# A change to a kernel

A Trainium2 kernel in raw Bass. Each change is traced through the code before it is run; then its result is given, and at the end why.

## The inputs

From the reference program:

~~~python
kernel_name = 'mk_conv_attn_hybrid_d2_conv_nchw512_r2_e72106'
~~~

The reference program's inputs, by name, type and shape:

~~~text
x: float32 [4, 256, 32, 32]
L0_conv_wq: float32 [32, 256]
L0_conv_bq: float32 [32]
L0_conv_wk: float32 [32, 256]
L0_conv_bk: float32 [32]
L0_conv_wv: float32 [256, 256]
L0_conv_bv: float32 [256]
L0_conv_gamma: float32 [1]
L1_attn_W1: float32 [256, 256]
L1_attn_W2: float32 [256, 256]
L1_attn_bias: float32 [256]
L1_ffn_expert_sel: float32 [32, 256]
L1_ffn_keys: float32 [32, 256, 64]
L1_ffn_values: float32 [32, 64, 256]
~~~

## The kernel

This version passes the check below. Parts that the changes do not touch are left out, as marked.

~~~python
import concourse.bass as bass
from concourse import mybir
from contextlib import ExitStack
F32 = mybir.dt.float32
F32R = mybir.dt.float32r
BF16 = mybir.dt.bfloat16
I32 = mybir.dt.int32
U32 = mybir.dt.uint32
ALU = mybir.AluOpType
ACT = mybir.ActivationFunctionType
AX = mybir.AxisListType
P = 128
B, C, H, W = 4, 256, 32, 32
HW = H * W
N = B * HW
TB = HW // P
NT = N // P
CH = C // P
QK = C // 8
WT = P // H
KB = W // WT
REACH = 32
NE, HID = 32, 64
CAP = N + P
ROW = C + 4
ID, WEIGHT, MEAN = C, C + 1, C + 2
HALF = P // 2
SLOT_TILES = (2 * N // HALF + NE) // 2
MIN_FULL = (2 * N - NE * (P - 1)) // P
GROUP = 4
NB = 4
XB = 8
EARLY = 3
SUMS = 4
SUM_ROWS = 8
TAIL_ROWS = 6
IN_PLACE = N - TAIL_ROWS * P
BLK = 8
LN_EPS = 1e-5
PB = NE * (HALF // BLK) // P
PR = NE * BLK // P
FILL_WARM = 6
DRAIN_WARM = 3
PLAN_WARM = 8
FIRST_WARM = 9
WARM = 14
PADROW = 2 * N
S_AV, S_TURN, S_MIX, S_NORM2, S_ROUTE, S_POS, S_SEND = 1, 2, 3, 4, 5, 6, 7
LAST = S_SEND
RB = 5
Q_STEP, K_STEP = 2, 3
def attention_moe(nc, x_cm, x_tok, wqk4, bqk4, wvT, bv, gamma, w1, w2, bias, selT, keys, values, out):
    slots_d = nc.dram_tensor("slot_rows", [NE * CAP + P, ROW], F32, kind="Internal").ap()
    with ExitStack() as ctx:
        def sb(name, shape, dt=F32):
            return ctx.enter_context(nc.sbuf_tensor(name, shape, dt))
        def ps(name, shape, dt=F32):
            return ctx.enter_context(nc.psum_tensor(name, shape, dt))
        def sem(name):
            return ctx.enter_context(nc.semaphore(name))
        wqk = sb("wqk", [P, CH, 5 * QK])
        bqk = sb("bqk", [4 * QK, 2])
        wv = sb("wv", [P, CH, C])
        gbv = sb("gbv", [P, C])
        gam = sb("gam", [P, 1])
        w12_hi = sb("w12_hi", [P, CH, 2, C], F32R)
        w12_lo = sb("w12_lo", [P, CH, 2, C], F32R)
        biasb = sb("biasb", [P, C])
        sels = sb("sels", [P, CH, NE])
        keys_s = sb("keys_s", [P, CH, NE, HID])
        values_s = sb("values_s", [P, NE, C])
        ident = sb("ident", [P, P])
        band = sb("band", [P, 2 * P])
        band_r = sb("band_r", [P, 2 * P], F32R)
        upper = sb("upper", [P, P], BF16)
        ones_b = sb("ones_b", [P, P], BF16)
# ... lines 77 to 83 left out
        out_ids = sb("out_ids", [P, NT, 2])
        pad_rows = sb("pad_rows", [P, BLK, ROW])
        half_neg = sb("half_neg", [P, 1])
        xc_or_xin = sb("xc_or_xin", [P, max(2 * CH * HW, NB * GROUP * ROW)])
        xc = xc_or_xin[:, 0:2 * CH * HW].rearrange("p (b a n) -> p b a n", b=2, a=CH)
        q_s = sb("q_s", [P, 2, TB, H])
        k_s = sb("k_s", [P, 2, WT, KB, W])
        k_once = sb("k_once", [P, KB * W])
        vT = sb("vT", [P, 2, KB, C])
        xt = sb("xt", [P, 4, C])
        prob = sb("prob", [P, 2, KB * WT, W])
        gmax = sb("gmax", [P, 2, WT * KB])
        gsum = sb("gsum", [P, 2, WT * KB])
        ginv = sb("ginv", [P, 2, WT * KB])
        t1 = sb("t1", [P, 3, C])
        t1b = sb("t1b", [P, 3, C])
        squares = sb("squares", [P, C])
        eps_col = sb("eps_col", [P, 1])
        mv1 = sb("mv1", [P, 2, 2])
        rstd1 = sb("rstd1", [P, 2, 3])
        u1 = sb("u1", [P, 2, C])
        uT_hi = sb("uT_hi", [P, 2, CH, P], F32R)
        uT_lo = sb("uT_lo", [P, 2, CH, P], F32R)
        z_hi = sb("z_hi", [P, 3, C], F32R)
        z_lo = sb("z_lo", [P, 3, C], F32R)
        t2 = sb("t2", [P, NT, C])
        w12 = t2[:, NT - 2 * CH:].rearrange("p (s a) n -> p s a n", s=2)
        w12_as = t2[:, NT - 2 * CH:].rearrange("p (s a) n -> p a s n", s=2)
        mv2 = sb("mv2", [P, 2, 2])
        rstd2 = sb("rstd2", [P, 2, 3])
        rows = sb("rows", [P, RB, 2, ROW])
        u2T = sb("u2T", [P, 2, CH, P])
        ex = sb("ex", [P, 2, NE])
        ex1 = sb("ex1", [P, 2, NE])
        sig = sb("sig", [P, 2, NE])
        top = sb("top", [P, 4, 8])
        topi = sb("topi", [P, 2, 8], U32)
        hot = sb("hot", [P, 2, 2, NE])
        hotb = sb("hotb", [P, 2, NE], BF16)
        seen = sb("seen", [P, NE], BF16)
        spot = sb("spot", [P, 2, NE])
        picked = sb("picked", [P, 2, 2, NE])
        slot = sb("slot", [P, RB, 2], I32)
        full_i = sb("full_i", [P, NE], I32)
        lists = sb("lists", [P, 3, NE])
        rest = sb("rest", [P, NE])
        tiles_i = sb("tiles_i", [P, NE], I32)
        tiles_f = sb("tiles_f", [P, NE])
        plan_f = t1b.rearrange("p b n -> p (b n)")
        drow = plan_f[:, 0:3 * NE]
        plan_x = xt.rearrange("p b n -> p (b n)")
# ... lines 135 to 177 left out
        X = ps("X", [P, 2048])
        bank = [X[:, i * 512:(i + 1) * 512] for i in range(4)] + [ps(f"bank{i}", [P, 512])[:, :] for i in range(4, 8)]
        E = X.rearrange("p (w c) -> p w c", w=WT)[:, :, 0:KB * W]
# ... lines 181 to 186 left out
        v_p = bank[7][:, C:2 * C]
        first_k_p, first_q_p = [bank[4], bank[5]], bank[6][:, 0:TB * H]
        first_v_p = [bank[i][:, C:2 * C] for i in (7, 4, 5, 6)]
        BEFORE_E, BEFORE_SUM, BEFORE_E1 = 1, 3, 4
        cnt_p = bank[4][:, 0:NE]
        sched_p = bank[7][0:4, 0:P]
        T_p = [bank[q].rearrange("p (k a n) -> p k a n", k=2, a=CH) for q in range(2)]
        H_two = [bank[2 + b].rearrange("p (w k n) -> p w k n", w=GROUP // 2, k=2) for b in range(2)]
        H_half = [bank[2 + b].rearrange("p (k n) -> p k n", k=GROUP) for b in range(2)]
        Y_p = [[bank[i + side].rearrange("p (k n) -> p k n", k=GROUP // 2) for side in range(2)] for i in (6, 4)]
        ld_wqk, ld_bqk, ld_first = sem("ld_wqk"), sem("ld_bqk"), [sem(f"ld_first{c}") for c in range(2)]
        ld_wv, ld_wmix, ld_bcast, ld_keys = sem("ld_wv"), sem("ld_wmix"), sem("ld_bcast"), sem("ld_keys")
        ld_xc = [sem(f"ld_xc{i}") for i in range(2)]
        ld_xt = [sem(f"ld_xt{i}") for i in range(4)]
        pick_step, next_step, spare_done, warm_ready = sem("pick_step"), sem("next_step"), sem("spare_done"), sem("warm_ready")
        const_raw, const_done, gbv_done = sem("const_raw"), sem("const_done"), sem("gbv_done")
        k_spread = sem("k_spread")
        q_mm, k_mm, q_out, k_out, v_mm, v_out = sem("q_mm"), sem("k_mm"), sem("q_out"), sem("k_out"), sem("v_mm"), sem("v_out")
        e_mm, max_done, centred, exp_done = sem("e_mm"), sem("max_done"), sem("centred"), sem("exp_done")
        sum_done, inv_done, prob_done, av_mm = sem("sum_done"), sem("inv_done"), sem("prob_done"), sem("av_mm")
        t1_done, mv1_done, ve1_done = sem("t1_done"), sem("mv1_done"), sem("ve1_done")
        rstd1_done, u1_done, t1b_done = sem("rstd1_done"), sem("u1_done"), sem("t1b_done")
        w_hi_done, w_lo_done, uT_hi_done = sem("w_hi_done"), sem("w_lo_done"), sem("uT_hi_done")
        uT_mm, uT_lo_done, hz_mm, h_mm, t2_done = sem("uT_mm"), sem("uT_lo_done"), sem("hz_mm"), sem("h_mm"), sem("t2_done")
        band_done, z_hi_done, z_lo_done = sem("band_done"), sem("z_hi_done"), sem("z_lo_done")
        mv2_done, ve2_done, rstd2_done = sem("mv2_done"), sem("ve2_done"), sem("rstd2_done")
        u2_done, u2_copied, u2T_mm, u2T_out = sem("u2_done"), sem("u2_copied"), sem("u2T_mm"), sem("u2T_out")
        lg_mm, ex_done, ex1_done, sig_done = sem("lg_mm"), sem("ex_done"), sem("ex1_done"), sem("sig_done")
        top_done, topi_done, hot_done = sem("top_done"), sem("topi_done"), sem("hot_done")
        hotb_done, pos_mm, seen_done, spot_done = sem("hotb_done"), sem("pos_mm"), sem("seen_done"), sem("spot_done")
        picked_done, slot_done, cols_done = sem("picked_done"), sem("slot_done"), sem("cols_done")
        scattered = [sem(f"scattered{i}") for i in range(RB)]
        cnt_mm, plan, padr_done = sem("cnt_mm"), sem("plan"), sem("padr_done")
        sched_done, sched_mm, sched_out = sem("sched_done"), sem("sched_mm"), sem("sched_out")
        ld_rows = [sem(f"ld_rows{i}") for i in range(XB)]
        nmr1_done, nmr2_done, pads_done = sem("nmr1_done"), sem("nmr2_done"), sem("pads_done")
        mean_done, rebuilt = sem("mean_done"), sem("rebuilt")
        zeroed = sem("zeroed")
        cols_out, T_mm, T_out, H_mm, hid_out = sem("cols_out"), sem("T_mm"), sem("T_out"), sem("H_mm"), sem("hid_out")
        keys_out, values_out, Y_mm, y_out = sem("keys_out"), sem("values_out"), sem("Y_mm"), sem("y_out")
        y_sent = [sem(f"y_sent{i}") for i in range(NB)]
        stored = sem("stored")
        ld_tail, tail_added, tail_stored = [sem(f"ld_tail{r}") for r in range(2)], sem("tail_added"), sem("tail_stored")
        def after(eng, s, n):
            if n > 0:
                eng.wait_ge(s, n)
        def loaded(eng, regs, words, largest):
            eng.reg_load(regs, words)
            return [eng.snap(r, min_val=0, max_val=largest) for r in regs]
        GROUPS = SLOT_TILES // GROUP
        NO_PAD_GROUPS = MIN_FULL // GROUP
        WHOLE_GROUPS = (2 * N - NE * HALF) // P // GROUP
        def parts(n):
            return 1 if n < WHOLE_GROUPS else 2
        def rows_loaded(n):
            return 16 * GROUP * sum(parts(m) for m in range(n % XB, n + 1, XB))
        def row_buffer(n):
            return xin[:, n % XB] if n % XB < NB else xin_far[:, n % XB - NB]
        def tail_rows(r):
            return out[r * N + IN_PLACE:(r + 1) * N, :].rearrange("(p k) e -> p (k e)", k=TAIL_ROWS)
        def tail_half(i):
            return slice(i * TAIL_ROWS * C // 2, (i + 1) * TAIL_ROWS * C // 2)
        def sent_before(n):
            return 16 * GROUP * (n // NB)
        def side_of(k):
            return slice((k % 2) * HID, (k % 2 + 1) * HID)
        def entries(what, n):
            at = n * 2 * GROUP
            part = 2 * what + at // P
            return sched_i[part:part + 1, at % P:at % P + 2 * GROUP]
        def proj_work(s):
            b, j = s // TB + 1, s % TB
            return (b, j) if s >= 0 and b < B else None
        def k_made(b):
            return 2 + b
        def tile(s, lag):
            return s - lag if 0 <= s - lag < NT else None
        def tiles(s, lag):
            if lag not in (S_MIX, S_NORM2, S_ROUTE):
                return [s - lag] if 0 <= s - lag < NT else []
            if s - lag == NT - 2:
                return [NT - 2, NT - 1]
            return [s - lag] if 0 <= s - lag < NT - 2 else []
        def hz_at(t):
            return bank[1 + t % 2] if t >= NT - 2 else hz_p
        def u2T_at(t):
            return bank[3][:, 0:C].rearrange("p (a n) -> p a n", a=CH) if t == NT - 1 else t2_p
        def pos_at():
            return bank[0][:, C:C + NE]
        def h_at(t):
            return hz_at(t)[:, 0:C]
        def z_at(t):
            return hz_at(t)[:, C:2 * C]
        def xc_loads(b):
            return 16 * (b // 2 + b % 2)
        def v_no(b, j):
            return b * KB + j
        def v_at(b, j):
            return bank[4][:, C:2 * C] if (b, j) == (1, 0) else v_p
        block = ctx.enter_context(nc.Block())
        @block.sync
        def _(sp):
            half = "(a p) n -> p a n"
            sp.dma_start(wqk[:, :, :], wqk4.rearrange(half, p=P)).then_inc(ld_wqk, 16)
            for c in range(2):
                sp.dma_start(xc[:, 0, :, c * HW // 2:(c + 1) * HW // 2],
                             x_cm[:, c * HW // 2:(c + 1) * HW // 2].rearrange(half, p=P)).then_inc(ld_first[c], 16)
            sp.dma_start(bqk[:, :], bqk4).then_inc(ld_bqk, 16)
            sp.dma_start(wv[:, :, :], wvT.rearrange(half, p=P)).then_inc(ld_wv, 16)
            sp.dma_start(gbv[:, :], bv.to_broadcast([P, C])).then_inc(ld_bcast, 16)
            sp.dma_start(gam[:, :], gamma.to_broadcast([P, 1])).then_inc(ld_bcast, 16)
            sp.dma_start(biasb[:, :], bias.to_broadcast([P, C])).then_inc(ld_bcast, 16)
            sp.dma_start(xc[:, 1, :, :], x_cm[:, HW:2 * HW].rearrange(half, p=P)).then_inc(ld_xc[1], 16)
            sp.dma_start(w12[:, 0], w1.rearrange(half, p=P)).then_inc(ld_wmix, 16)
            sp.dma_start(w12[:, 1], w2.rearrange(half, p=P)).then_inc(ld_wmix, 16)
            sp.dma_start(sels[:, :, :], selT.rearrange(half, p=P)).then_inc(ld_wmix, 16)
            def spread_k(b):
                sp.wait_ge(k_out, k_made(b))
                after(sp, e_mm, TB * (b - 1))
                for c in range(WT):
                    for g in range(WT):
                        sp.dma_start(k_s[c * QK:(c + 1) * QK, b % 2, g].rearrange("p j v -> p (j v)"),
                                     k_once[g * QK:(g + 1) * QK, :]).then_inc(k_spread, 16)
            for t in range(NT):
                if t == 4:
                    sp.dma_start(keys_s[:, :, :, :], keys.rearrange("(a p) e h -> p a e h", p=P)).then_inc(ld_keys, 16)
                    for side in range(2):
                        sp.dma_start(values_s[side * HID:(side + 1) * HID, :, :], values).then_inc(ld_keys, 16)
                if t >= 4:
                    sp.wait_ge(t1_done, t - 3)
                sp.dma_start(xt[:, t % 4, :], x_tok[t * P:(t + 1) * P, :]).then_inc(ld_xt[t % 4], 16)
                if t % TB == TB - 1 and t // TB + 1 < B:
                    spread_k(t // TB + 1)
                b = t // TB + 2
                if t % TB == 4 and 2 <= b < B:
                    sp.wait_ge(v_mm, v_no(b - 2, KB - 1) + 1)
                    sp.wait_ge(q_mm, b - 1)
                    sp.wait_ge(k_mm, k_made(b - 2))
                    sp.dma_start(xc[:, b % 2, :, :],
                                 x_cm[:, b * HW:(b + 1) * HW].rearrange(half, p=P)).then_inc(ld_xc[b % 2], 16)
            sp.wait_ge(const_done, 1)
            sp.dma_start(slots_d[NE * CAP:NE * CAP + P, :], pad_rows[:, 0, :]).then_inc(spare_done, 16)
            sp.wait_ge(spare_done, 16)
            sp.wait_ge(sched_out, 1)
            starts = [sp.alloc_register(f"start{k}") for k in range(2 * GROUP)]
            def load_group(n):
                start = loaded(sp, starts, entries(1, n), NE * CAP)
                if n == 0:
                    for i in range(RB):
                        sp.wait_ge(scattered[i], 2 * 16 * len(range(i, NT, RB)))
                if n == NB:
                    sp.wait_ge(u2_copied, NT)
                if n >= XB:
                    sp.wait_ge(cols_out, 2 * (n - XB) + 2)
                    sp.wait_ge(rebuilt, n - XB + 1)
                for k in range(GROUP):
                    if parts(n) == 1:
                        sp.dma_start(row_buffer(n)[:, k, :], slots_d[bass.ds(start[2 * k], P), :]).then_inc(ld_rows[n % XB], 16)
                    else:
                        for r in range(2):
                            sp.dma_start(row_buffer(n)[r * HALF:(r + 1) * HALF, k, :],
                                         slots_d[bass.ds(start[2 * k + r], HALF), :]).then_inc(ld_rows[n % XB], 16)
            for n in range(GROUPS):
                if n == NO_PAD_GROUPS:
                    sp.wait_ge(pads_done, 16 * (PB + PR))
                load_group(n)
            for i in range(NB):
                sp.wait_ge(y_sent[i], sent_before(GROUPS))
            sp.dma_start(tail[:, 0], tail_rows(0)).then_inc(ld_tail[0], 16)
            sp.wait_ge(tail_added, 1)
            sp.wait_ge(stored, 16 * SUMS)
            sp.dma_start(tail_rows(0)[:, tail_half(0)], tail[:, 0, tail_half(0)]).then_inc(tail_stored, 16)
            sp.wait_ge(tail_stored, 32)
        @block.gpsimd
        def _(pool):
            g = nc.gpsimd
            g.memset(ident[:, :], 0.0).then_inc(const_raw, 1)
            g.memset(upper[:, :], 1.0).then_inc(const_raw, 1)
            g.iota(band[:, :], pattern=[[1, 2 * P]], base=0, channel_multiplier=-1,
                   allow_small_or_imprecise_dtypes=True).then_inc(const_raw, 1)
            g.memset(pad_rows[:, :, :], 0.0).then_inc(const_raw, 1)
            g.memset(half_neg[:, :], -0.5)
            g.memset(eps_col[:, :], LN_EPS)
            g.memset(ones_b[:, :], 1.0)
            g.memset(ones_f[:, :], 1.0)
            g.memset(seen[:, :], 0.0)
            g.memset(rows[:, :, 1, MEAN:MEAN + 2], 0.0)
            g.iota(iota_e[:, :, :], pattern=[[0, 3], [1, NE]], base=0, channel_multiplier=0, allow_small_or_imprecise_dtypes=True)
            g.iota(ebase[:, :], pattern=[[CAP, NE]], base=0, channel_multiplier=0, allow_small_or_imprecise_dtypes=True)
            g.iota(entry[:, :], pattern=[[P, 2]], base=0, channel_multiplier=1, allow_small_or_imprecise_dtypes=True)
            g.iota(at_row[:, :], pattern=[[HALF * P, 2]], base=0, channel_multiplier=HALF, allow_small_or_imprecise_dtypes=True)
            g.memset(rowt[:, 3 * NE:3 * NE + 1], float(NE * CAP))
            g.memset(next_e[:, :, :], 1.0).then_inc(next_step, 1)
            pool.wait_ge(next_step, 1)
            g.memset(next_e[:, 0:2, NE - 1:NE], 1.0 - NE)
            g.memset(next_e[:, 2:3, NE - 1:NE], 0.0).then_inc(next_step, 1)
            for cols, pick, per in ((PB, pick_b, HALF // BLK), (PR, pick_r, BLK)):
                g.memset(pick[:, :, :], 1.0).then_inc(pick_step, 1)
            for n, (cols, pick, per) in enumerate(((PB, pick_b, HALF // BLK), (PR, pick_r, BLK))):
                pool.wait_ge(pick_step, 2 + 2 * n)
                g.affine_select(out=pick[:, :, :], in_=pick[:, :, :], compare_op=ALU.is_ge, fill=0.0, base=0,
                                pattern=[[P, cols], [-per, NE]], channel_multiplier=1).then_inc(pick_step, 1)
                pool.wait_ge(pick_step, 3 + 2 * n)
                g.affine_select(out=pick[:, :, :], in_=pick[:, :, :], compare_op=ALU.is_ge, fill=0.0, base=per - 1,
                                pattern=[[-P, cols], [per, NE]], channel_multiplier=-1).then_inc(pick_step, 1)
            g.iota(ebase_b[:, 0, :], pattern=[[CAP // BLK - HALF // BLK, NE]], base=0, channel_multiplier=0,
                   allow_small_or_imprecise_dtypes=True)
            g.iota(ebase_b[:, 1, :], pattern=[[CAP // BLK, NE]], base=0, channel_multiplier=0,
# ... lines 395 to 403 left out
            g.affine_select(out=upper[:, :], in_=upper[:, :], compare_op=ALU.is_gt, fill=0.0, base=0,
                            pattern=[[1, P]], channel_multiplier=-1).then_inc(const_raw, 1)
            g.affine_select(out=band[:, :], in_=band[:, :], compare_op=ALU.is_gt, fill=0.0, base=0,
                            pattern=[[1, 2 * P]], channel_multiplier=-1).then_inc(const_raw, 1)
            g.iota(pad_rows[:, :, ID], pattern=[[1, BLK]], base=PADROW, channel_multiplier=BLK,
                   allow_small_or_imprecise_dtypes=True).then_inc(const_raw, 1)
            pool.wait_ge(const_raw, 9)
            g.affine_select(out=band[:, :], in_=band[:, :], compare_op=ALU.is_ge, fill=0.0, base=REACH,
                            pattern=[[-1, 2 * P]], channel_multiplier=1).then_inc(const_done, 1)
            def layer_norm_factors(t, mv_t, rstd, used, ve_done, rstd_done, nmr_done):
                pool.wait_ge(ve_done, t + 1)
                after(pool, used, t - 1)
                g.tensor_tensor(rstd[:, t % 2, 1:2], rstd[:, t % 2, 0:1], half_neg[:, :], ALU.pow).then_inc(rstd_done, 1)
                pool.wait_ge(rstd_done, t + 1)
                g.tensor_scalar(rstd[:, t % 2, 2:3], mv_t[:, 0:1], rstd[:, t % 2, 1:2], -1.0 / C,
                                ALU.mult, ALU.mult).then_inc(nmr_done, 1)
            def scatter_rows(t, r):
                g.indirect_dma_start(
                    out=slots_d, out_offset=bass.IndirectOffsetOnAxis(ap=slot[:, t % RB, r:r + 1], axis=0),
                    in_=rows[:, t % RB, r, :], in_offset=None).then_inc(scattered[t % RB], 16)
            def add_bias(t):
                if t == 0:
                    pool.wait_ge(ld_bcast, 48)
                pool.wait_ge(t1_done, t + 1)
                after(pool, t2_done, t - 2)
                g.tensor_tensor(t1b[:, t % 3], t1[:, t % 3], biasb[:, :], ALU.add).then_inc(t1b_done, 1)
            def rows_complete(t):
                pool.wait_ge(slot_done, t + 1)
                pool.wait_ge(cols_done, t + 1)
            def send(t):
                rows_complete(t)
                scatter_rows(t, 0)
                scatter_rows(t, 1)
            def scale_by_sums(t):
                pool.wait_ge(inv_done, t + 1)
                g.tensor_tensor(prob[:, t % 2], prob[:, t % 2],
                                ginv[:, t % 2].unsqueeze(2).to_broadcast([P, WT * KB, W]), ALU.mult).then_inc(prob_done, 1)
            def first_factors(t):
                layer_norm_factors(t, mv1[:, t % 2], rstd1, u1_done, ve1_done, rstd1_done, nmr1_done)
            def second_factors(t):
                layer_norm_factors(t, mv2[:, t % 2], rstd2, u2_copied, ve2_done, rstd2_done, nmr2_done)
# ... lines 445 to 458 left out
            def first_row(t):
                rows_complete(t)
                scatter_rows(t, 0)
            def second_row(t):
                scatter_rows(t, 1)
# ... lines 464 to 483 left out
            def fill_block(c):
                g.indirect_dma_start(
                    out=blocks_d, out_offset=bass.IndirectOffsetOnAxis(ap=pad_b_i[:, c:c + 1], axis=0),
                    in_=pad_rows[:, :, :].rearrange("p k c -> p (k c)"), in_offset=None,
                    bounds_check=NE * CAP // BLK - 1, oob_is_err=False).then_inc(pads_done, 16)
            def fill_row(c):
                g.indirect_dma_start(
                    out=slots_d, out_offset=bass.IndirectOffsetOnAxis(ap=pad_r_i[:, c:c + 1], axis=0),
                    in_=pad_rows[:, 0, :], in_offset=None,
                    bounds_check=NE * CAP - 1, oob_is_err=False).then_inc(pads_done, 16)
            for c in range(PR):
                fill_row(c)
            def send_group(n):
                pool.wait_ge(cols_out, 2 * n + 2)
                for k in range(GROUP):
                    pool.wait_ge(y_out, GROUP * n + k + 1)
                    g.indirect_dma_start(
                        out=out, out_offset=bass.IndirectOffsetOnAxis(ap=dest[:, n % (2 * NB), k:k + 1], axis=0),
                        in_=yb[:, n % NB, k, :], in_offset=None,
                        bounds_check=2 * N - 1, oob_is_err=False).then_inc(y_sent[n % NB], 16)
# ... lines 504 to 515 left out
        def _(act):
            a = nc.scalar
            def q_evac(b, src):
                act.wait_ge(q_mm, b + 1)
                after(act, e_mm, TB * (b - 1))
                a.activation(q_s[:, b % 2].rearrange("p t h -> p (t h)"), src, ACT.Identity, bias=bqk[:, 1:2]).then_inc(q_out, 1)
            def k_evac(b):
                act.wait_ge(k_mm, k_made(b))
                after(act, k_spread, 16 * WT * WT * (b - 1))
                a.activation(k_once.rearrange("p (j v) -> p j v", j=KB), qk_p.rearrange("p (v j) -> p j v", j=KB), ACT.Identity, bias=bqk[:, 0:1]).then_inc(k_out, 1)
# ... lines 526 to 528 left out
            q_evac(0, first_q_p)
            def first_norm(t):
                act.wait_ge(nmr1_done, t + 1)
                after(act, uT_mm, t - 1)
                a.activation(u1[:, t % 2], t1[:, t % 3], ACT.Identity, bias=rstd1[:, t % 2, 2:3],
                             scale=rstd1[:, t % 2, 1:2]).then_inc(u1_done, 1)
            def squared(x, mv_t, rstd_t, t, x_done, rstd_done, mv_done, ve_done):
                act.wait_ge(x_done, t + 1)
                after(act, ve_done, t)
                a.activation(squares[:, :], x, ACT.Square, bias=mv_t[:, 0:1], scale=-float(C),
                             accum_out=mv_t[:, 1:2]).then_inc(mv_done, 1)
                act.wait_ge(mv_done, t + 1)
                after(act, rstd_done, t - 1)
                a.activation(rstd_t[:, 0:1], mv_t[:, 1:2], ACT.Identity, bias=eps_col[:, 0:1], scale=1.0 / C ** 3).then_inc(ve_done, 1)
            def first_squares(t):
                squared(t1[:, t % 3], mv1[:, t % 2], rstd1[:, t % 2], t, t1_done, rstd1_done, mv1_done, ve1_done)
            def second_squares(t):
                squared(t2[:, t], mv2[:, t % 2], rstd2[:, t % 2], t, t2_done, rstd2_done, mv2_done, ve2_done)
            def turned(t):
                act.wait_ge(uT_mm, t + 1)
                after(act, hz_mm, t - 1)
                a.activation(uT_hi[:, t % 2], uT_p, ACT.Copy).then_inc(uT_hi_done, 1)
            def z_high(t):
                act.wait_ge(hz_mm, t + 1)
                after(act, h_mm, t - 1)
                a.activation(z_hi[:, t % 3], z_at(t), ACT.Copy).then_inc(z_hi_done, 1)
            def second_turned(t):
                act.wait_ge(u2T_mm, t + 1)
                after(act, lg_mm, t - 1)
                a.activation(u2T[:, t % 2], u2T_at(t), ACT.Copy).then_inc(u2T_out, 1)
            def logits_exp(t):
                act.wait_ge(lg_mm, t + 1)
                after(act, ex1_done, t - 1)
                a.activation(ex[:, t % 2], lg_p, ACT.Exp, scale=-1.0).then_inc(ex_done, 1)
            def second_copy(t):
                a.activation(rows[:, t % RB, 1, 0:C], t2[:, t], ACT.Identity, bias=rstd2[:, t % 2, 2:3],
                             scale=rstd2[:, t % 2, 1:2]).then_inc(u2_copied, 1)
            def second_norm(t):
                act.wait_ge(nmr2_done, t + 1)
                after(act, scattered[t % RB], 32 * (t // RB))
                a.activation(rows[:, t % RB, 0, 0:C], t2[:, t], ACT.Identity, bias=rstd2[:, t % 2, 2:3],
                             scale=rstd2[:, t % 2, 1:2]).then_inc(u2_done, 1)
            def second_factors_kept(t):
                a.activation(rows[:, t % RB, 0, MEAN + 1:MEAN + 2], rstd2[:, t % 2, 0:1], ACT.Copy,
                             scale=rstd2[:, t % 2, 1:2])
                a.activation(rows[:, t % RB, 0, MEAN:MEAN + 1], mv2[:, t % 2, 0:1], ACT.Copy, scale=1.0 / C).then_inc(mean_done, 1)
            def columns_written(t):
                a.activation(rows[:, t % RB, :, ID], out_ids[:, t, :], ACT.Copy)
                act.wait_ge(top_done, t + 1)
                a.activation(rows[:, t % RB, :, WEIGHT], top[:, t % 4, 0:2], ACT.Copy).then_inc(cols_done, 1)
            for s in range(NT):
                for t in tiles(s, S_MIX):
                    turned(t)
                for t in tiles(s, S_ROUTE):
                    second_turned(t)
                for t in tiles(s, S_TURN):
                    first_norm(t)
                for t in tiles(s, S_ROUTE):
                    second_copy(t)
                act.wait_ge(centred, s + 1)
                a.activation(prob[:, s % 2], prob[:, s % 2], ACT.Exp).then_inc(exp_done, 1)
                for t in tiles(s, S_POS):
                    columns_written(t)
                for t in tiles(s, S_NORM2):
                    second_squares(t)
                for t in tiles(s, S_ROUTE):
                    logits_exp(t)
                if s == 0:
                    act.wait_ge(ld_wmix, 48)
                    a.activation(w12_hi[:, :, :, :], w12_as, ACT.Copy).then_inc(w_hi_done, 1)
                    act.wait_ge(const_done, 1)
                    a.activation(band_r[:, :], band[:, :], ACT.Copy).then_inc(band_done, 1)
                work = proj_work(s)
                if work and work[1] == Q_STEP:
                    q_evac(work[0], qk_p)
                elif work and work[1] == K_STEP:
                    k_evac(work[0])
                for t in tiles(s, S_NORM2):
                    second_norm(t)
                for t in tiles(s, S_MIX):
                    z_high(t)
                for t in tiles(s, S_NORM2):
                    second_factors_kept(t)
                for t in tiles(s, S_AV):
                    first_squares(t)
            turned(NT - 3)
            columns_written(NT - 6)
            second_copy(NT - 5)
            first_norm(NT - 2)
            first_squares(NT - 1)
            second_squares(NT - 4)
            turned(NT - 2)
            second_turned(NT - 5)
            z_high(NT - 3)
            z_high(NT - 2)
            logits_exp(NT - 5)
            first_norm(NT - 1)
# ... lines 626 to 655 left out
            def transposed(n):
                for q in range(2):
                    act.wait_ge(T_mm, 2 * n + q + 1)
                    if n >= 2:
                        act.wait_ge(H_mm, n - 1)
                    a.activation(uT[:, n % 2, 2 * q:2 * q + 2], T_p[q], ACT.Copy).then_inc(T_out, 1)
            def residual(n):
                after(act, y_sent[n % NB], sent_before(n))
                act.wait_ge(ld_rows[n % XB], rows_loaded(n))
                for k in range(GROUP):
                    done = a.activation(yb[:, n % NB, k, :], row_buffer(n)[:, k, 0:C], ACT.Identity,
                                        bias=row_buffer(n)[:, k, MEAN:MEAN + 1], scale=row_buffer(n)[:, k, MEAN + 1:MEAN + 2])
                done.then_inc(rebuilt, 1)
            experts = [act.alloc_register(f"keys_expert{k}") for k in range(2 * GROUP)]
            def keys_copied(n):
                expert = loaded(act, experts, entries(0, n), NE - 1)
                if n >= 2:
                    act.wait_ge(H_mm, n - 1)
                for k in range(GROUP):
                    for r in range(parts(n)):
                        into = kk_two[:, n % 2, k // 2] if parts(n) == 1 else kk_half[:, n % 2, k]
                        done = a.activation(into[:, :, side_of(k if parts(n) == 1 else r)], keys_s[:, :, bass.ds(expert[2 * k + r], 1), :].rearrange(
                            "p a e n -> p a (e n)"), ACT.Copy)
                done.then_inc(keys_out, 1)
            act.wait_ge(sched_out, 1)
# ... lines 681 to 690 left out
                    keys_copied(n + 1)
                residual(n)
                if n + 2 < GROUPS:
                    transposed(n + 2)
            for i in range(NB):
                act.wait_ge(y_sent[i], sent_before(GROUPS))
            a.dma_start(tail[:, 1], tail_rows(1)).then_inc(ld_tail[1], 16)
            act.wait_ge(tail_added, 2)
            act.wait_ge(stored, 16 * SUMS)
            a.dma_start(tail_rows(0)[:, tail_half(1)], tail[:, 0, tail_half(1)]).then_inc(tail_stored, 16)
        @block.vector
        def _(dve):
            v = nc.vector
            def first_k_evac(c):
                dve.wait_ge(k_mm, c + 1)
                v.tensor_scalar(k_s[:, 0, :, :, c * W // 2:(c + 1) * W // 2],
                                first_k_p[c].rearrange("p (v j g) -> p g j v", g=WT, j=KB),
                                bqk[:, 0:1], None, ALU.add).then_inc(k_out, 1)
            def v_evac(b, j):
                dve.wait_ge(v_mm, v_no(b, j) + 1)
                after(dve, av_mm, TB * (b - 1))
                src = first_v_p[j % len(first_v_p)] if b == 0 else v_at(b, j)
                v.scalar_tensor_tensor(out=vT[:, b % 2, j, :], in0=src, scalar=gam[:, 0:1], in1=gbv[:, :],
                                       op0=ALU.mult, op1=ALU.add).then_inc(v_out, 1)
            v.memset(warm[:, :], 0.0).then_inc(warm_ready, 1)
            dve.wait_ge(ld_bqk, 16)
            for c in range(2):
                first_k_evac(c)
            def z_low(t):
                dve.wait_ge(z_hi_done, t + 1)
                v.tensor_tensor(z_lo[:, t % 3], z_at(t), z_hi[:, t % 3].bitcast(F32), ALU.subtract).then_inc(z_lo_done, 1)
            def first_sum(t):
                dve.wait_ge(av_mm, t + 1)
                dve.wait_ge(ld_xt[t % 4], 16 * (t // 4 + 1))
                after(dve, t1b_done, t - 2)
                after(dve, u1_done, t - 2)
                after(dve, nmr1_done, t - 1)
                v.scalar_tensor_tensor(out=t1[:, t % 3], in0=av_p, scalar=1.0, in1=xt[:, t % 4], op0=ALU.mult, op1=ALU.add,
                                       accum_out=mv1[:, t % 2, 0:1]).then_inc(t1_done, 1)
            def turned_low(t):
                dve.wait_ge(uT_hi_done, t + 1)
                v.tensor_tensor(uT_lo[:, t % 2], uT_p, uT_hi[:, t % 2].bitcast(F32), ALU.subtract).then_inc(uT_lo_done, 1)
            def second_sum(t):
                dve.wait_ge(h_mm, t + 1)
                dve.wait_ge(t1b_done, t + 1)
                after(dve, mean_done, t - 1)
                v.scalar_tensor_tensor(out=t2[:, t], in0=h_at(t), scalar=1.0, in1=t1b[:, t % 3], op0=ALU.mult, op1=ALU.add,
                                       accum_out=mv2[:, t % 2, 0:1]).then_inc(t2_done, 1)
            def chosen(t):
                dve.wait_ge(topi_done, t + 1)
                v.tensor_tensor(hot[:, t % 2], iota_e[:, 0:2, :], topi[:, t % 2, 0:2].unsqueeze(2).to_broadcast([P, 2, NE]),
                                ALU.is_equal).then_inc(hot_done, 1)
            def both_chosen(t):
                dve.wait_ge(hot_done, t + 1)
                after(dve, pos_mm, t - 1)
                v.tensor_tensor(hotb[:, t % 2], hot[:, t % 2, 0], hot[:, t % 2, 1], ALU.add).then_inc(hotb_done, 1)
            def place(t):
                dve.wait_ge(pos_mm, t + 1)
                v.tensor_tensor(spot[:, t % 2], pos_at(), ebase[:, :], ALU.add).then_inc(spot_done, 1)
                if t < NT - 1:
                    v.tensor_tensor(seen[:, :], seen[:, :], hotb[:, t % 2], ALU.add).then_inc(seen_done, 1)
            def entry_rows(t):
                dve.wait_ge(spot_done, t + 1)
                v.tensor_tensor(picked[:, t % 2], hot[:, t % 2],
                                spot[:, t % 2].unsqueeze(1).to_broadcast([P, 2, NE]), ALU.mult).then_inc(picked_done, 1)
            def rows_of_slots(t):
                dve.wait_ge(picked_done, t + 1)
                after(dve, scattered[t % RB], 32 * (t // RB))
                with nc.allow_low_precision(reason="a sum of whole numbers below 2**24, written as int32"):
                    v.tensor_reduce(slot[:, t % RB], picked[:, t % 2], AX.X, ALU.add).then_inc(slot_done, 1)
            for s in range(NT):
                work = proj_work(s - 1)
                if work and s > 1:
                    v_evac(work[0], work[1])
                for t in tiles(s, S_NORM2):
# ... lines 766 to 818 left out
            def place_rows(t):
                place(t)
                entry_rows(t)
                rows_of_slots(t)
            def plus_one(t):
                dve.wait_ge(ex_done, t + 1)
                v.tensor_scalar(ex1[:, t % 2], ex[:, t % 2], 1.0, None, ALU.add).then_inc(ex1_done, 1)
            def sigmoid(t):
                dve.wait_ge(ex1_done, t + 1)
                v.reciprocal(sig[:, t % 2], ex1[:, t % 2]).then_inc(sig_done, 1)
            def two_best(t):
                dve.wait_ge(sig_done, t + 1)
                after(dve, cols_done, t - 3)
                v.max(top[:, t % 4], sig[:, t % 2]).then_inc(top_done, 1)
            def best_places(t):
                dve.wait_ge(top_done, t + 1)
                v.max_index(topi[:, t % 2], top[:, t % 4], sig[:, t % 2]).then_inc(topi_done, 1)
            def last_bias(t):
                dve.wait_ge(t1b_done, NT - S_MIX)
                dve.wait_ge(t1_done, t + 1)
                after(dve, t2_done, t - 2)
                v.tensor_tensor(t1b[:, t % 3], t1[:, t % 3], biasb[:, :], ALU.add).then_inc(t1b_done, 1)
# ... lines 841 to 968 left out
            def hidden(n):
# ... lines 970 to 972 left out
                for r in range(2):
                    side = side_of(r)
                    if parts(n) == 1:
                        v.tensor_scalar(hT[side, n % 2], H_two[n % 2][side, :, r, :], 0.0, None, ALU.max).then_inc(hid_out, 1)
                    else:
                        tokens = slice(r * HALF, (r + 1) * HALF)
                        v.tensor_scalar(hT_half[side, n % 2, :, tokens], H_half[n % 2][side, :, tokens], 0.0, None,
                                        ALU.max).then_inc(hid_out, 1)
            def columns(n):
                dve.wait_ge(ld_rows[n % XB], rows_loaded(n))
                after(dve, y_sent[n % NB], sent_before(n - NB))
                v.tensor_copy(dest[:, n % (2 * NB), :], row_buffer(n)[:, :, ID]).then_inc(cols_out, 1)
                v.tensor_copy(wgt[:, n % (2 * NB), :], row_buffer(n)[:, :, WEIGHT]).then_inc(cols_out, 1)
            def weighted(n):
                dve.wait_ge(cols_out, 2 * n + 2)
                dve.wait_ge(rebuilt, n + 1)
                dve.wait_ge(Y_mm, n + 1)
                for k in range(GROUP):
                    v.scalar_tensor_tensor(out=yb[:, n % NB, k, :], in0=Y_p[n % 2][k % 2][:, k // 2, :],
                                           scalar=wgt[:, n % (2 * NB), k:k + 1], in1=yb[:, n % NB, k, :],
                                           op0=ALU.mult, op1=ALU.add).then_inc(y_out, 1)
            experts = [dve.alloc_register(f"values_expert{k}") for k in range(2 * GROUP)]
            def values_copied(n):
                expert = loaded(dve, experts, entries(0, n), NE - 1)
                if n >= 2:
                    dve.wait_ge(Y_mm, n - 1)
                for k in range(GROUP):
                    for r in range(parts(n)):
                        side = side_of(k if parts(n) == 1 else r)
                        into = vv[side, n % 2, k // 2, 0, :] if parts(n) == 1 else vv_half[side, n % 2, k, :]
                        done = v.tensor_copy(into, values_s[side, bass.ds(expert[2 * k + r], 1), :].rearrange("p e n -> p (e n)"))
                done.then_inc(values_out, 1)
            dve.wait_ge(ld_keys, 48)
            for i in range(RB):
                dve.wait_ge(scattered[i], 2 * 16 * len(range(i, NT, RB)))
            values_copied(0)
            for n in range(EARLY):
# ... lines 1010 to 1027 left out
        def _(pe):
            m = nc.tensor
            def first_k_proj(c):
                for a in range(CH):
                    mm = m.matmul(first_k_p[c], wqk[:, a, 0:4 * QK], xc[:, 0, a, c * 512:(c + 1) * 512],
                                  start=(a == 0), stop=(a == CH - 1))
                mm.then_inc(k_mm, 1)
            def k_proj(b):
                for a in range(CH):
                    tokens = xc[:, b % 2, a, :].rearrange("p (v j g) -> p g v j", g=WT, j=KB)
                    for g in range(WT):
                        mm = m.matmul(qk_p[g * QK:(g + 1) * QK, :], wqk[:, a, 0:QK], tokens[:, g],
                                      start=(a == 0), stop=(a == CH - 1))
                mm.then_inc(k_mm, 1)
            def q_proj(b, dst):
                for a in range(CH):
                    tokens = xc[:, b % 2, a, :].rearrange("p (t w h) -> p w t h", w=WT, h=H)
                    for c in range(WT):
                        mm = m.matmul(dst[c * QK:(c + 1) * QK, :], wqk[:, a, 4 * QK:5 * QK], tokens[:, c],
                                      start=(a == 0), stop=(a == CH - 1))
                mm.then_inc(q_mm, 1)
            def v_proj(b, j, dst):
                if b > 0 and j == 0:
                    pe.wait_ge(ld_xc[b % 2], xc_loads(b))
                terms = [(xc[:, b % 2, a, j * P:(j + 1) * P], wv[:, a, :]) for a in range(CH)]
                for i, (x, w) in enumerate(terms):
                    mm = m.matmul(dst, x, w, start=(i == 0), stop=(i == len(terms) - 1))
                mm.then_inc(v_mm, 1)
            def first_v_proj(j):
                after(pe, v_out, max(0, j + 1 - len(first_v_p)))
                if j == 1:
                    pe.wait_ge(k_out, 1)
                elif j == 2:
                    pe.wait_ge(k_out, 2)
                elif j == 3:
                    pe.wait_ge(q_out, 1)
                v_proj(0, j, first_v_p[j % len(first_v_p)])
            pe.wait_ge(warm_ready, 1)
            for _ in range(FIRST_WARM):
# ... lines 1067 to 1072 left out
            def energies(t):
                b, tb = t // TB, t % TB
                after(pe, centred, t)
                after(pe, spot_done, t - S_SEND)
                pe.wait_ge(q_out, b + 1)
                if b == 0:
                    pe.wait_ge(k_out, k_made(b))
                else:
                    pe.wait_ge(k_spread, 16 * WT * WT * b)
                for c in range(WT):
# ... lines 1083 to 1109 left out
            def mix(t):
                pe.wait_ge(uT_lo_done, t + 1)
                if t < NT - 2:
                    after(pe, t2_done, t)
                else:
                    pe.wait_ge(centred, NT)
                pe.wait_ge(w_lo_done, 1)
                terms = [(u, w, a) for a in range(CH) for u, w in ((uT_hi, w12_hi), (uT_hi, w12_lo), (uT_lo, w12_hi))]
                for i, (u, w, a) in enumerate(terms):
                    mm = m.matmul(hz_at(t), u[:, t % 2, a, :], w[:, a].rearrange("p s n -> p (s n)"),
                                  start=(i == 0), stop=(i == len(terms) - 1))
                mm.then_inc(hz_mm, 1)
            def second_turn(t):
                pe.wait_ge(u2_done, t + 1)
                if t < NT - 1:
                    after(pe, u2T_out, t)
                    after(pe, ex_done, t)
                else:
                    pe.wait_ge(centred, NT)
                for a in range(CH):
                    mm = m.transpose(u2T_at(t)[:, a, :], rows[:, t % RB, 0, a * P:(a + 1) * P], ident[:, :])
                mm.then_inc(u2T_mm, 1)
            def memory(t):
                pe.wait_ge(z_lo_done, t + 1)
                pe.wait_ge(band_done, 1)
                sides = [(band_r[:, 0:P], t)] + ([(band_r[:, P:2 * P], t - 1)] if t % TB > 0 else [])
                terms = [(b_, z[:, n % 3, :]) for b_, n in sides for z in (z_hi, z_lo)]
                for i, (b_, z) in enumerate(terms):
                    mm = m.matmul(h_at(t), b_, z, start=False, stop=(i == len(terms) - 1), skip_group_check=True)
                mm.then_inc(h_mm, 1)
            def logits(t):
                pe.wait_ge(u2T_out, t + 1)
                after(pe, ex_done, t)
                for a in range(CH):
                    mm = m.matmul(lg_p, u2T[:, t % 2, a, :], sels[:, a, :], start=(a == 0), stop=(a == CH - 1))
                mm.then_inc(lg_mm, 1)
            def attend(t):
                b = t // TB
                pe.wait_ge(prob_done, t + 1)
                pe.wait_ge(v_out, min(t + 1 + TB, B * KB) if t > 0 else KB)
                after(pe, t1_done, t)
                pr = prob[:, t % 2].rearrange("p (j w) v -> p j (w v)", w=WT)
                for j in range(KB):
                    mm = m.matmul(av_p, pr[:, j, :], vT[:, b % 2, j, :], start=(j == 0), stop=(j == KB - 1))
                mm.then_inc(av_mm, 1)
            def turn(t):
                pe.wait_ge(u1_done, t + 1)
                after(pe, uT_lo_done, t)
                for a in range(CH):
                    mm = m.transpose(uT_p[:, a, :], u1[:, t % 2, a * P:(a + 1) * P], ident[:, :])
                mm.then_inc(uT_mm, 1)
            for s in range(NT):
# ... lines 1162 to 1177 left out
                work = proj_work(s)
                if work and work[1] in (Q_STEP, K_STEP):
                    b, j = work
                    after(pe, uT_lo_done, s - S_TURN)
                    if j == Q_STEP:
                        q_proj(b, qk_p)
                    else:
                        pe.wait_ge(q_out, b + 1)
                        k_proj(b)
# ... lines 1187 to 1195 left out
                for t in tiles(s, S_TURN):
                    if work and work[1] == Q_STEP:
                        pe.wait_ge(q_out, work[0] + 1)
                    elif work and work[1] == K_STEP:
                        pe.wait_ge(k_out, k_made(work[0]))
                    turn(t)
            def kept_warm(n):
                pe.wait_ge(t1_done, NT)
                for _ in range(n):
                    m.matmul(bank[7], ones_b[:, :], warm[:, :], start=True, stop=True)
# ... lines 1206 to 1241 left out
            def transposes(n):
                pe.wait_ge(ld_rows[n % XB], rows_loaded(n))
                for q in range(2):
                    if n >= 1:
                        pe.wait_ge(T_out, 2 * (n - 1) + q + 1)
                    for k in (2 * q, 2 * q + 1):
                        for a in range(CH):
                            mm = m.transpose(T_p[q][:, k % 2, a, :], row_buffer(n)[:, k, a * P:(a + 1) * P], ident[:, :])
                    mm.then_inc(T_mm, 1)
            def hidden(n):
# ... lines 1252 to 1255 left out
                if parts(n) == 1:
                    for two in range(GROUP // 2):
                        pair = slice(2 * two, 2 * two + 2)
                        for a in range(CH):
                            mm = m.matmul(H_two[n % 2][:, two], kk_two[:, n % 2, two, a, :], uT[:, n % 2, pair, a, :],
                                          start=(a == 0), stop=(a == CH - 1))
                else:
                    for k in range(GROUP):
                        for a in range(CH):
# ... lines 1265 to 1267 left out
            def outputs(n):
# ... lines 1269 to 1274 left out
                for k in range(GROUP):
                    h, w = ((hT[side_of(k), n % 2, k // 2], vv[side_of(k), n % 2, k // 2, 0, :]) if parts(n) == 1
                            else (hT_half[:, n % 2, k], vv_half[:, n % 2, k, :]))
                    mm = m.matmul(Y_p[n % 2][k % 2][:, k // 2, :], h, w, start=True, stop=True)
                mm.then_inc(Y_mm, 1)
# ... lines 1280 to 1292 left out
def kernel(**inputs):
# ... lines 1294 to 1298 left out
    laid = {
# ... lines 1300 to 1302 left out
        "bqk4": np.stack([np.tile(a["L0_conv_bk"], 4), np.tile(a["L0_conv_bq"], 4)], axis=1),
# ... lines 1304 to 1315 left out
    args = [nc.dram_tensor(k, v.shape, mybir.dt.from_np(v.dtype), kind="ExternalInput").ap() for k, v in laid.items()]
    args.append(nc.dram_tensor("out", [2 * N, C], F32, kind="ExternalOutput").ap())
    attention_moe(nc, *args)
    r = run_bass_kernel_spmd(nc, [laid], core_ids=[0])
    tokens = r.results[0]["out"][0:N]
    return tokens.reshape(B, HW, C).transpose(0, 2, 1).reshape(B, C, H, W)
~~~

## The check

Each version is built for the chip and then run in the instruction-level simulator with its race detector on. The run must end, and the outputs must be finite and agree with the reference within bounds. A version can fail by a data race, a semaphore race, a deadlock, NaN or inf, wrong values, a read of memory that it has not written, or a refusal by the build. The simulator fills memory that was never written with NaN and refuses most reads of bytes that still belong to an earlier tile.

## Change 1, to the kernel above

~~~diff
--- before.py
+++ after.py
@@ -48,6 +48,8 @@
 S_AV, S_TURN, S_MIX, S_NORM2, S_ROUTE, S_POS, S_SEND = 1, 2, 3, 4, 5, 6, 7
 LAST = S_SEND
 RB = 5
+END_COPY = 7
+LAST_FULL = 4
 Q_STEP, K_STEP = 2, 3
 def attention_moe(nc, x_cm, x_tok, wqk4, bqk4, wvT, bv, gamma, w1, w2, bias, selT, keys, values, out):
     slots_d = nc.dram_tensor("slot_rows", [NE * CAP + P, ROW], F32, kind="Internal").ap()
@@ -106,6 +108,8 @@
         uT_lo = sb("uT_lo", [P, 2, CH, P], F32R)
         z_hi = sb("z_hi", [P, 3, C], F32R)
         z_lo = sb("z_lo", [P, 3, C], F32R)
+        z_end = sb("z_end", [P, 2, C], F32R)
+        band_end = sb("band_end", [P, P], F32R)
         t2 = sb("t2", [P, NT, C])
         w12 = t2[:, NT - 2 * CH:].rearrange("p (s a) n -> p s a n", s=2)
         w12_as = t2[:, NT - 2 * CH:].rearrange("p (s a) n -> p a s n", s=2)
@@ -209,6 +213,7 @@
         w_hi_done, w_lo_done, uT_hi_done = sem("w_hi_done"), sem("w_lo_done"), sem("uT_hi_done")
         uT_mm, uT_lo_done, hz_mm, h_mm, t2_done = sem("uT_mm"), sem("uT_lo_done"), sem("hz_mm"), sem("h_mm"), sem("t2_done")
         band_done, z_hi_done, z_lo_done = sem("band_done"), sem("z_hi_done"), sem("z_lo_done")
+        z_ended, end_clear = [sem(f"z_ended{i}") for i in range(2)], sem("end_clear")
         mv2_done, ve2_done, rstd2_done = sem("mv2_done"), sem("ve2_done"), sem("rstd2_done")
         u2_done, u2_copied, u2T_mm, u2T_out = sem("u2_done"), sem("u2_copied"), sem("u2T_mm"), sem("u2T_out")
         lg_mm, ex_done, ex1_done, sig_done = sem("lg_mm"), sem("ex_done"), sem("ex1_done"), sem("sig_done")
@@ -257,6 +262,10 @@
         def proj_work(s):
             b, j = s // TB + 1, s % TB
             return (b, j) if s >= 0 and b < B else None
+        def end_copied(t):
+            return 0 <= t < NT - LAST_FULL and t % TB < TB - 1
+        def ends_copied(t):
+            return len([n for n in range(t % 2, t + 1, 2) if end_copied(n)])
         def k_made(b):
             return 2 + b
         def tile(s, lag):
@@ -307,6 +316,12 @@
                     for g in range(WT):
                         sp.dma_start(k_s[c * QK:(c + 1) * QK, b % 2, g].rearrange("p j v -> p (j v)"),
                                      k_once[g * QK:(g + 1) * QK, :]).then_inc(k_spread, 16)
+            def copy_end(t):
+                sp.wait_ge(z_lo_done, t + 1)
+                after(sp, h_mm, t)
+                for part, z in enumerate((z_hi, z_lo)):
+                    sp.dma_start(z_end[part * REACH:(part + 1) * REACH, t % 2, :].bitcast(F32),
+                                 z[P - REACH:P, t % 3, :].bitcast(F32)).then_inc(z_ended[t % 2], 16)
             for t in range(NT):
                 if t == 4:
                     sp.dma_start(keys_s[:, :, :, :], keys.rearrange("(a p) e h -> p a e h", p=P)).then_inc(ld_keys, 16)
@@ -315,6 +330,8 @@
                 if t >= 4:
                     sp.wait_ge(t1_done, t - 3)
                 sp.dma_start(xt[:, t % 4, :], x_tok[t * P:(t + 1) * P, :]).then_inc(ld_xt[t % 4], 16)
+                if end_copied(t - END_COPY):
+                    copy_end(t - END_COPY)
                 if t % TB == TB - 1 and t // TB + 1 < B:
                     spread_k(t // TB + 1)
                 b = t // TB + 2
@@ -324,6 +341,9 @@
                     sp.wait_ge(k_mm, k_made(b - 2))
                     sp.dma_start(xc[:, b % 2, :, :],
                                  x_cm[:, b * HW:(b + 1) * HW].rearrange(half, p=P)).then_inc(ld_xc[b % 2], 16)
+            for t in range(NT - END_COPY, NT):
+                if end_copied(t):
+                    copy_end(t)
             sp.wait_ge(const_done, 1)
             sp.dma_start(slots_d[NE * CAP:NE * CAP + P, :], pad_rows[:, 0, :]).then_inc(spare_done, 16)
             sp.wait_ge(spare_done, 16)
@@ -551,6 +571,8 @@
             def z_high(t):
                 act.wait_ge(hz_mm, t + 1)
                 after(act, h_mm, t - 1)
+                if end_copied(t - 3):
+                    act.wait_ge(z_ended[(t - 3) % 2], 32 * ends_copied(t - 3))
                 a.activation(z_hi[:, t % 3], z_at(t), ACT.Copy).then_inc(z_hi_done, 1)
             def second_turned(t):
                 act.wait_ge(u2T_mm, t + 1)
@@ -597,6 +619,8 @@
                     act.wait_ge(ld_wmix, 48)
                     a.activation(w12_hi[:, :, :, :], w12_as, ACT.Copy).then_inc(w_hi_done, 1)
                     act.wait_ge(const_done, 1)
+                    for side in range(2):
+                        a.activation(band_end[side * REACH:(side + 1) * REACH, :], band[P - REACH:P, P:2 * P], ACT.Copy)
                     a.activation(band_r[:, :], band[:, :], ACT.Copy).then_inc(band_done, 1)
                 work = proj_work(s)
                 if work and work[1] == Q_STEP:
@@ -713,6 +737,8 @@
                 v.scalar_tensor_tensor(out=vT[:, b % 2, j, :], in0=src, scalar=gam[:, 0:1], in1=gbv[:, :],
                                        op0=ALU.mult, op1=ALU.add).then_inc(v_out, 1)
             v.memset(warm[:, :], 0.0).then_inc(warm_ready, 1)
+            v.memset(z_end[2 * REACH:P, :, :].bitcast(F32), 0.0)
+            v.memset(band_end[2 * REACH:P, :].bitcast(F32), 0.0).then_inc(end_clear, 1)
             dve.wait_ge(ld_bqk, 16)
             for c in range(2):
                 first_k_evac(c)
@@ -1132,8 +1158,13 @@
             def memory(t):
                 pe.wait_ge(z_lo_done, t + 1)
                 pe.wait_ge(band_done, 1)
-                sides = [(band_r[:, 0:P], t)] + ([(band_r[:, P:2 * P], t - 1)] if t % TB > 0 else [])
-                terms = [(b_, z[:, n % 3, :]) for b_, n in sides for z in (z_hi, z_lo)]
+                terms = [(band_r[:, 0:P], z[:, t % 3, :]) for z in (z_hi, z_lo)]
+                if end_copied(t - 1):
+                    pe.wait_ge(end_clear, 1)
+                    pe.wait_ge(z_ended[(t - 1) % 2], 32 * ends_copied(t - 1))
+                    terms.append((band_end[:, :], z_end[:, (t - 1) % 2, :]))
+                elif t % TB > 0:
+                    terms += [(band_r[:, P:2 * P], z[:, (t - 1) % 3, :]) for z in (z_hi, z_lo)]
                 for i, (b_, z) in enumerate(terms):
                     mm = m.matmul(h_at(t), b_, z, start=False, stop=(i == len(terms) - 1), skip_group_check=True)
                 mm.then_inc(h_mm, 1)
~~~

### Trace

1. The hunks in order.
- Constants `END_COPY = 7`, `LAST_FULL = 4`.
- New SBUF tensors `z_end` [128, 2, 256] and `band_end` [128, 128], both F32R: 2048 + 512 bytes per partition.
- New semaphores `z_ended[0..1]`, `end_clear`.
- Helpers `end_copied(t)` (t < 28 and t % 8 < 7) and `ends_copied(t)`.
- `copy_end(t)` on SP: two SBUF-to-SBUF DMAs of partitions 96..127 of `z_hi`, `z_lo` into `z_end` partitions 0..31 and 32..63, through `bitcast(F32)`.
- Call of `copy_end(t - 7)` in SP's loop, then a tail loop over t = 25..31.
- `z_high` waits on `z_ended`.
- Two ScalarE copies into `band_end[0:32]` and `band_end[32:64]`.
- Two VectorE memsets of partitions 64..127 of `z_end` and `band_end`; the second increments `end_clear`.
- `memory(t)` replaces two terms with one matmul `band_end` × `z_end`.

2. Is the arithmetic the same? The last select keeps `band[p, c]` where `REACH - c + p >= 0`, so for columns c ≥ 128 only p ≥ 96 is nonzero. The old terms summed band[96..127] against `z_hi` and `z_lo` of tile t-1. The new term stacks the same 32 band rows twice against hi and lo rows; rows 64..127 are zero on both operands. The sum is equal. `start=False` is unchanged and the columns of `h_at(t)` are the same. For t - 1 = 28, 29, 30 the `elif` keeps the old terms; t % 8 == 0 gives neither.

3. Counts. Each `copy_end` adds 32 to `z_ended[t % 2]`. Even: t = 0 gives 32, t = 6 gives 128, t = 26 gives 14 × 32 = 448. Odd: 1, 3, 5 give 96, 7 is skipped, 9 gives 128; 27 gives 11 × 32 = 352 (14 odd values less 7, 15, 23). The SP loop copies t = 0..24, the tail 25, 26, 27. Can a later copy fill an earlier count? `copy_end(t)` waits `h_mm >= t`, so `memory(t-1)`, which waited for the full count of copy t-2, is complete. ScalarE's wait in `z_high(t+1)` on copy t-2 has the value 32 × ends_copied(t-2), and copy t can already be in flight; since copy t is issued only after that value was reached, the wait is met by the increments of copy t-2 alone.

4. Slot hazards. `z_end[:, t % 2]` was last read by `memory(t-1)`; `after(sp, h_mm, t)` closes that. After a skip (t = 9, previous odd copy 5, read by `memory(6)`) the wait `h_mm >= 9` covers it. The source `z_hi[:, t % 3]` is rewritten by `z_high(t+3)`, which waits `z_ended[(t - 3) % 2]`; `z_low(t+3)` waits `z_hi_done`, so `z_lo` is covered through it. `z_lo_done >= t+1` implies `z_hi` is written, as `z_low` waits `z_hi_done`.

5. Does SP's position close a cycle? At loop trip t, SP issues `xt(t)`, then blocks in `copy_end(t-7)` on `z_lo_done >= t-6` and `h_mm >= t-7`. `z_high(t-7)` sits at step t-4; it needs `first_sum(t-7)` and earlier ScalarE work of that step, `first_norm(t-6)`. TensorE up to step t-4 needs `xt` up to about t-5, all issued. In the other direction, `memory(u)` needs copy u-1, issued at trip u+6, which first waits `t1_done >= u+3`, that is `first_sum(u+2)`, at step u+3 (S_AV = 1). `memory(u)` follows `z_low(u)` at step u+3 or later. `first_sum(u+2)` needs `attend(u+2)` on TensorE. If `attend(u+2)` stands before `memory(u)` in TensorE's order there is no cycle. `z_high(u)` is late in ScalarE's step u+3, after the Exp of that step, and `second_squares(u)` is at step u+4, so `memory(u)` lies between those. The TensorE loop (1162 to 1195) and the VectorE loop (766 to 818) are left out, so the exact order is not decided here.

6. `spread_k(b)` at trip 7 waits `k_out >= 3`, made at step 3; it follows `copy_end(0)`, which needs step 4. `energies(8)` needs it at step 8. `memory(1)` needs copy 0, issued before `spread_k(1)`. Copy 1 comes at trip 8 after the 16 spread DMAs are issued; no wait on later work appears. At trip 12 the waits `v_mm >= 8`, `q_mm >= 1`, `k_mm >= 2` are already met; at trip 20 they name batch 1, finished by step 8. The tail copies 25..27 need `z_low(27)` at step 31 and `memory(26)`, with all `xt` issued. `z_high(30)`, which overwrites slot 0, waits for copy 27; `mix(30)` does not need it.

7. Memsets and `end_clear`. `v.memset(z_end[2 * REACH:P...])` carries no increment; the next VectorE memset carries `.then_inc(end_clear, 1)`. The reader is the matmul after `pe.wait_ge(end_clear, 1)`. The Trainium skill page "PSUM — Partial Sum Buffer" states that the ScalarE and VectorE queues are strict FIFO and that an increment attached to an engine instruction fires on its completion. The first memset precedes the second in that queue, so `end_clear` covers both. The DMAs write partitions 0..63 and the memset 64..127: disjoint.

8. `band_end` copies. They follow `act.wait_ge(const_done, 1)` and precede the `band_r` copy that increments `band_done`, which `memory` waits on; the order rests on the same FIFO statement. Input starts at partition 96, outputs at 0 and 32, each 32 partitions inside one quadrant. The Trainium skill does not say whether a ScalarE activation may shift partitions between input and output.

9. Operand legality. `z_end` and `band_end` are F32R matmul operands, partly written as F32 through `bitcast(F32)`. The Trainium skill page "DMA: Bandwidth & Descriptors" states that a float32r destination always casts and casts need GpSimd; the bitcast on both sides makes the SP DMA a plain F32 copy, so that rule is met. The bits copied are already produced as F32R by `z_high` and `z_low`. Whether the back end accepts an F32-typed memset or DMA as producer of an F32R matmul operand, the Trainium skill does not say; every other F32R tensor printed is written by a compute engine under its F32R name. This remains an open risk of refusal, not shown by any printed line.

10. Space grows by 2560 bytes per partition and three semaphores; the SBUF total cannot be formed because allocations are left out.

11. Weighing. Values, counts and slot reuse close on printed lines. No certain fault was found. The open risks are a build refusal over F32-typed writes into F32R operands or the partition-shifted ScalarE copy, then a cycle through `t1_done` in the unseen order. The riskiest new access is the DMA read of `z_hi`/`z_lo` against `z_high(t+3)`, closed by `act.wait_ge(z_ended[(t - 3) % 2], 32 * ends_copied(t - 3))`. The version is expected to pass.

Verdict before the run: it passes the check (chance of passing: 60 in 100).

### Result

The version passed the check. It also gave the right result on a Trainium2 chip.

## Why change 1 passed

A near version failed with a data race:

~~~text
RaceCondition: Serialization hazard (Pool instruction with Q7 core 4 writing SBUF partitions 64-79 then Pool instruction with Q7 core 0 writing SBUF partitions 64-79): the earlier instruction is Pool instruction #10 and engine Pool is only synchronized with Pool instructions through #4 when the current instruction issues; two Q7 cores both reading, or both writing, the same 16 SBUF partitions at the same time can corrupt data and hang the Pool engine (seen on trn2 hardware). Make the Pool engine wait for the earlier instruction's completion before it issues the current one.
Earlier instruction:
[cut]
~~~

From that version to this one:

~~~diff
--- before.py
+++ after.py
@@ -387,6 +387,4 @@
             g.memset(pad_rows[:, :, :], 0.0).then_inc(const_raw, 1)
             g.memset(half_neg[:, :], -0.5)
-            g.memset(z_end[2 * REACH:P, :, :].bitcast(F32), 0.0)
-            g.memset(band_end[2 * REACH:P, :].bitcast(F32), 0.0).then_inc(end_clear, 1)
             g.memset(eps_col[:, :], LN_EPS)
             g.memset(ones_b[:, :], 1.0)
@@ -740,4 +738,6 @@
                                        op0=ALU.mult, op1=ALU.add).then_inc(v_out, 1)
             v.memset(warm[:, :], 0.0).then_inc(warm_ready, 1)
+            v.memset(z_end[2 * REACH:P, :, :].bitcast(F32), 0.0)
+            v.memset(band_end[2 * REACH:P, :].bitcast(F32), 0.0).then_inc(end_clear, 1)
             dve.wait_ge(ld_bqk, 16)
             for c in range(2):
~~~

The weakest place was the clearing of `z_end[2 * REACH:P]` and `band_end[2 * REACH:P]`. The new matmul in `memory` reads all 128 partitions of both, while the DMAs and ScalarE copies fill only 0..63.

The near version issued these memsets on GpSimd, between `half_neg` and `eps_col`, with no wait. In a Pool compute instruction the Q7 cores count from the operand's start partition. An operand starting at 0 gives partitions 64-79 to core 4; one starting at `2 * REACH` = 64 gives them to core 0. The message names exactly that pair of cores and states the rule: two cores writing the same 16 partitions at once can corrupt data and hang Pool, so the later instruction must wait for the earlier one's completion. The pair is likely the `half_neg` memset and the `z_end` memset. The Trainium skill, "GPSIMD Engine Reference", states that consecutive Pool instructions are no barrier between cores. The printed neighbouring memsets all start at partition 0, so each partition stayed with one core.

The passing version issues them as `v.memset`. VectorE's queue is strict FIFO, `.then_inc(end_clear, 1)` sits on the second memset, and `pe.wait_ge(end_clear, 1)` precedes the reader. The chip run gave the right result.

The trace in hindsight. Step 7 decided it, with steps 3 and 4; it did not note that the choice of VectorE over GpSimd mattered.

Step 6 is false at "they name batch 1, finished by step 8": trip 20 has b = 4, which fails `2 <= b < B`, so those three waits are not issued there; trip 4 names batch 0 and trip 12 names batch 1 (`v_mm >= 16`, `q_mm >= 2`, `k_mm >= 3`), not "`v_mm >= 8`".

Steps 5 and 6 rested on left-out loops. The result settles steps 5, 8, 9 and 10.

To carry over. When a change adds a GpSimd compute instruction whose operand starts at a partition other than 0, check which Q7 core serves each 16 partitions in it and in its unsynchronized neighbours; two different cores both reading, or both writing, the same 16 partitions need a completion wait or an explicit drain between the instructions, or another engine.
